# A change to a kernel

A Trainium2 kernel in Tile for eight cores. Each change is traced through the code before it is run; then its result is given, and at the end why.

## The inputs

From the reference program:

~~~python
kernel_name = 'mk_xattn_seq_d1_seqx_r4_61881b'
~~~

The reference program's inputs, by name, type and shape, before any split over the cores:

~~~text
x: bfloat16 [8, 512, 320]
ctx_2048: bfloat16 [8, 1601, 512]
fside_Bx4x4_0: bfloat16 [8, 4, 4]
L0_xattn_w_q: bfloat16 [320, 320]
L0_xattn_w_k: bfloat16 [512, 320]
L0_xattn_w_v: bfloat16 [512, 320]
L0_xattn_w_k_ip: bfloat16 [512, 320]
L0_xattn_w_v_ip: bfloat16 [512, 320]
L0_xattn_w_out: bfloat16 [320, 320]
L0_xattn_b_out: bfloat16 [320]
~~~

## The kernel

This version passes the check below. Parts that the changes do not touch are left out, as marked.

~~~python
import numpy as np
import concourse.bass as bass
import concourse.tile as tile
from concourse import mybir
from concourse.libnrt import get_dma_mask_from_physical, logical_to_physical_core_id
from concourse.libnrt import PhysicalAddress
from concourse.masks import make_identity
BF = mybir.dt.bfloat16
F32 = mybir.dt.float32
ALU = mybir.AluOpType
ACTF = mybir.ActivationFunctionType
AX = mybir.AxisListType
H, DH, D, C = 20, 16, 320, 512
NQ, NK, NIP = 512, 1593, 8
NT = 12
KPAD = 1664
SHIFT = -20.0
LOW, HIGH = 1e-25, 1e30
TRI = [128, 128, 64]
STAGES = [[2 * k, 2 * k + 1] for k in range(6)]
REST = 6
def input_shard_spec():
    ax = ("core_a", "core_b", "hbm")
    return {
        "x": (ax, None, None),
        "ctx_2048": (ax, None, None),
        "fside_Bx4x4_0": (ax, None, None),
    }
def _constants():
    p = np.arange(128)
    c = np.zeros((128, 32), np.float32)
    c[:, 0:2] = ((p[:, None] % 32) // 16 == np.arange(2)).astype(np.float32)
    c[:, 4:12] = (p[:, None] // 16 == np.arange(8)).astype(np.float32)
    c[:, 12] = p % 32
    c[:, 13:17] = p[:, None] // 32 + 4 * np.arange(4)
    c[:, 17] = (p < 57).astype(np.float32)
    c[:, 18] = ((p >= 64) & (p < 121)).astype(np.float32)
    return c
def kernel(tc, ins, outs):
# ... lines 40 to 45 left out
    V, S, P, T = nc.vector, nc.scalar, nc.gpsimd, nc.tensor
    table = nc.inline_tensor(_constants(), name="consts_tab")
    from contextlib import ExitStack
    with ExitStack() as st:
        pool = st.enter_context(tc.tile_pool(name="keep", bufs=1))
        wpool = st.enter_context(tc.tile_pool(name="work", bufs=2))
        pst = ExitStack()
        ppool = pst.enter_context(tc.tile_pool(name="probs", bufs=29))
        ps_s = st.enter_context(tc.psum_pool(name="ps_s", bufs=2))
        ps_p = st.enter_context(tc.psum_pool(name="ps_p", bufs=2))
        PART = [(0, 0, 128), (1, 0, 128), (2, 0, 128), (3, 0, 64), (3, 64, 64)]
        every = [pool.tile([n, 7, D], BF, name=f"every{i}") for i, (_, _, n) in enumerate(PART)]
        rest = [pool.tile([128, D], BF, name=f"res{i}") for i in range(5)]
        res = [rest[i][lo:lo + n, :] for i, (_, lo, n) in enumerate(PART)]
        xi = pool.tile([128, D], F32, name="xi")
        cst = pool.tile([128, 32], F32, name="cst")
        ident = pool.tile([128, 128], BF, name="ident")
        xs = pool.tile([128, 4, D], BF, name="xs")
        cxg = [ppool.tile([128, 3, C], BF, name="cx", tag="pr") for _ in range(7)]
        cx = lambda t: cxg[t // 2][:, t % 2, :]
        zero = pool.tile([128, 512], BF, name="zero")
        wq_s = pool.tile([128, 3, 384], BF, name="wq_s")
        wk_s = pool.tile([128, 4, D], BF, name="wk_s")
        wv_s = pool.tile([128, 4, D], BF, name="wv_s")
        wki_s = pool.tile([128, 4, D], BF, name="wki_s")
        wvi_s = pool.tile([128, 4, D], BF, name="wvi_s")
        wo_s = pool.tile([128, 3, D], BF, name="wo_s")
        wo_p = pool.tile([128, 3, D], BF, name="wo_p")
        bo_s = pool.tile([128, D], BF, name="bo_s")
        bb_s = pool.tile([128, 16], BF, name="bb_s")
        def ctx_load(i):
            nc.sync.dma_start(out=cxg[i][:, 0:2, :], in_=ctx[0, i * 256:(i + 1) * 256, :].rearrange("(t p) c -> p t c", p=128))
# ... lines 78 to 96 left out
        xT = pool.tile([128, 3, NQ], BF, name="xT")
        QT = pool.tile([128, 3, NQ], BF, name="QT")
        QM = [pool.tile([128, 3, 2, 128], BF, name=f"QM{q}") for q in range(4)]
        cxT = pool.tile([128, 4, KPAD], BF, name="cxT")
        cipT = pool.tile([128, 4, NIP], BF, name="cipT")
        KT = pool.tile([128, 2, KPAD], BF, name="KT")
        KT2 = pool.tile([128, 3, 256], BF, name="KT2")
        KP = pool.tile([128, 3, 128], BF, name="KP")
        VA = pool.tile([128, 13, H, 32], BF, name="VA")
        xb = pool.tile([128, 4, D], F32, name="xb")
        on2 = [pool.tile([128, 3, 4, 32], BF, name=f"on{k}") for k in range(2)]
        warm = pool.tile([128, 1], F32, name="warm")
# ... lines 109 to 111 left out
        with tc.manual_schedule(engines={mybir.EngineType.PE, mybir.EngineType.Activation, mybir.EngineType.DVE}):
# ... lines 113 to 129 left out
            wt3 = ps_s.tile([128, 3, 512], F32, name="wt", tag="sc")
            wt = wt3[:, 0, :]
            def heat(n):
                for _ in range(n):
                    T.matmul(wt, lhsT=zero[:, 0:128], rhs=zero[:], start=True, stop=True)
            def x_T(t, n, pt=None):
                if pt is None:
                    pt = ps_p.tile([128, 3, 2, 128], BF, name="pt", tag="pp")
                for k in range(n):
                    for c in range(3):
                        T.transpose(pt[0:TRI[c], c, k, :], xs[:, t + k, c * 128:c * 128 + TRI[c]], ident[:])
                w = n * 128
                V.tensor_copy(out=xT[:, 0:2, t * 128:t * 128 + w], in_=pt[:, 0:2, 0:n, :].rearrange("p c k q -> p c (k q)"))
                V.tensor_copy(out=xT[0:64, 2, t * 128:t * 128 + w], in_=pt[0:64, 2, 0:n, :].rearrange("p k q -> p (k q)"))
            def ctx_T(t, early=False):
                pt = ps_p.tile([128, 2, 4, 128], BF, name="pt", tag="pp")
# ... lines 146 to 152 left out
                for k in range(2):
                    if early and k:
                        pt = ps_p.tile([128, 2, 4, 128], BF, name="pt", tag="pp")
                    if t == 2 and k:
                        pt2, pt = pt, ps_p.tile([128, 2, 4, 128], BF, name="pt", tag="pp")
# ... lines 158 to 168 left out
            def q_proj(g, lo, hi, pq=None):
                n, early = hi - lo, lo == 0 and g < 2
                if pq is None:
                    pq = ps_p.tile([128, 512], F32, name="pq", tag="pp")
                for c in range(3):
                    T.matmul(pq[:, 0:n], lhsT=wq_s[0:TRI[c], c, g * 128:(g + 1) * 128], rhs=xT[0:TRI[c], c, lo:hi], start=c == 0, stop=c == 2)
                if lo == 0:
                    masks(0, g, pq[:, 0:128])
                if early:
                    S.activation(out=QT[:, g, lo:hi], in_=pq[:, 0:n], func=ACTF.Copy)
                else:
                    V.tensor_copy(out=QT[:, g, lo:hi], in_=pq[:, 0:n])
            def masks(qb, g, src=None):
                if src is None:
                    src = QT[:, g, qb * 128:(qb + 1) * 128]
                for hb in range(2):
                    V.tensor_scalar(out=QM[qb][:, g, hb, :], in0=src,
                                    scalar1=cst[:, hb:hb + 1], scalar2=None, op0=ALU.mult)
            def k_proj(s, g, pk=None):
                lo, n, m = s * 256, 256 if s < REST else 128, 128 if g < 2 else 64
                if pk is None:
                    pk = ps_p.tile([128, 512], F32, name="pk", tag="pp")
                for c in range(4):
                    T.matmul(pk[0:m, 0:n], lhsT=wk_s[:, c, g * 128:g * 128 + m], rhs=cxT[:, c, lo:lo + n], start=c == 0, stop=c == 3)
                if g < 2:
                    V.tensor_copy(out=KT[:, g, lo:lo + n], in_=pk[:, 0:n])
                if s == REST:
                    for r in range(m // 32):
                        V.tensor_copy(out=KP[32 * r:32 * r + 32, g, 64 * (r % 2):64 * (r % 2) + 64], in_=pk[32 * r:32 * r + 32, 0:64])
            def k_pair(i):
                pk = ps_p.tile([128, 512], F32, name="pk", tag="pp")
                for c in range(4):
                    for o in range(2):
                        T.matmul(pk[64 * o:64 * o + 64, 0:256], lhsT=wk_s[:, c, 256:320], rhs=cxT[:, c, (4 * i + 2 * o) * 128:(4 * i + 2 * o + 2) * 128],
                                 start=c == 0, stop=c == 3, skip_group_check=True, tile_position=(0, 64 * o))
                V.tensor_copy(out=KT2[:, i, :], in_=pk[:, 0:256])
            def v_proj(t):
                pv = ps_p.tile([128, D], F32, name="pv", tag="pp")
                for c in range(4):
                    T.matmul(pv[:], lhsT=cxT[:, c, t * 128:(t + 1) * 128], rhs=wv_s[:, c, :], start=c == 0, stop=c == 3)
                V.tensor_copy(out=VA[:, t, :, 0:16], in_=pv[:].rearrange("p (h d) -> p h d", h=H))
                if t == NT:
                    va = VA[:, t, :, :].rearrange("p (u k b) d -> p u k b d", k=2, b=2)
                    for k in range(2):
                        V.tensor_scalar(out=va[:, :, k, :, :], in0=va[:, :, k, :, :],
                                        scalar1=cst[:, 17 + k:18 + k], scalar2=None, op0=ALU.mult)
# ... lines 215 to 232 left out
            for qb in range(4):
                banks += bank_list(qb)
            chunks = []
            k = 0
            while k < len(banks):
                n = 3
                chunks.append(list(range(k, min(k + n, len(banks)))))
                k += n
            where = {}
            def s_mm(ci, ch):
                n = len(ch)
                ps = ps_s.tile([128, 3, 2, 256], F32, name="sc", tag="sc")
                pr = ppool.tile([128, 3, 4, 128], BF, name="pr", tag="pr")
                order = [(banks[b][j][3] < NT, j, i) for j in range(2) for i, b in enumerate(ch)]
                for _, j, i in sorted(order):
                    for qb, g, r, t, *hf in [banks[ch[i]][j]]:
                        if hf:
                            rows, h = slice(32 * r, 32 * r + 32), hf[0]
                            for k in range(2):
                                T.matmul(ps[:, i, j, 128 * k:128 * k + 128].rearrange("p (h q) -> p h q", h=2), lhsT=KT2[rows, t // 4, 128 * k:128 * k + 128],
                                         rhs=QM[qb][rows, g, :, 64 * h:64 * h + 64], start=True, stop=True, tile_position=(rows.start, 0))
                            continue
                        if t == NT:
                            rows = slice(32 * r, 32 * r + 64)
                            lhsT = KP[rows, g, :]
                        else:
                            rows = slice(32 * r, 32 * r + 32)
                            lhsT = KT[rows, g, t * 128:(t + 1) * 128] if g < 2 else KT2[rows, t // 4, t % 2 * 128:t % 2 * 128 + 128]
                        T.matmul(ps[:, i, j, :], lhsT=lhsT, rhs=QM[qb][rows, g, :, :].rearrange("p h q -> p (h q)"), start=True, stop=True,
                                 tile_position=(rows.start, 0))
                S.activation(out=pr[:, 0:n, :, :].rearrange("p n h q -> p n (h q)"), in_=ps[:, 0:n, :, :].rearrange("p n j q -> p n (j q)"),
                             func=ACTF.Exp, bias=SHIFT, scale=0.25)
                for i, b in enumerate(ch):
                    where[b] = (pr, i, ci)
            acc = {}
            seen = set()
            def av(bs, kind):
                for j in range(2):
                    todo = []
                    for b, jj, h in bs:
                        if jj != j:
                            continue
                        pr, i, _ = where[b]
                        qb, g, r, t, *hf = banks[b][j]
                        for rr in ((r, r + 1) if t == NT else (r,)):
                            for hb in range(2):
                                head = 8 * g + 2 * (rr % 2 if g == 2 else rr) + hb
                                if hf:
                                    for k in range(2):
                                        todo.append((head, t + k, pr[:, i, 2 * j + k, 64 * hb:64 * hb + 64]))
                                elif h is None:
                                    todo.append((head, t, pr[:, i, 2 * j + hb, :]))
                                else:
                                    todo.append((head, t, pr[:, i, 2 * j + hb, 64 * h:64 * h + 64]))
                    if todo and len(todo[0][2].shape) and any(len(banks[b][0]) == 5 for b, _, _ in bs):
                        todo.sort(key=lambda x: x[1] % 2)
                    for head, t, rhs in todo:
                        u, hh = head // 4, head % 4
                        if (qb, kind) not in acc:
                            acc[qb, kind] = ps_p.tile([128, 1 if kind else 4, 128 if kind < 2 else 64], F32, name="acc", tag="pp")
                        a, col = acc[qb, kind], u % 4
                        key = (qb, kind, hh)
                        T.matmul(a[32 * hh:32 * hh + 32, col, :], lhsT=VA[:, t, head, :], rhs=rhs,
                                 start=key not in seen, stop=True, skip_group_check=True, tile_position=(0, 32 * hh))
                        seen.add(key)
            PI = pool.tile([128, 2, NQ], BF, name="PI")
            VWo = pool.tile([128, 2, D], BF, name="VWo")
            bdk = pool.tile([128, 3, 8, NIP], BF, name="bdk")
            bdv = pool.tile([128, 3, 8, NIP], BF, name="bdv")
            sip = pool.tile([128, 4, H, NIP], F32, name="sip")
            mx = pool.tile([128, 4, H], F32, name="mx")
            pn = pool.tile([128, 4, H, NIP], BF, name="pn")
            mk = pool.tile([128, 4, 8], F32, name="mk")
            def ip_kv(w, bd):
                if True:
                    pk = ps_p.tile([128, 3, NIP], F32, name="pki", tag="pp")
                    for g in range(3):
                        for c in range(4):
                            T.matmul(pk[0:TRI[g], g, :], lhsT=w[:, c, g * 128:g * 128 + TRI[g]], rhs=cipT[:, c, :],
                                     start=c == 0, stop=c == 3)
                    for g in range(3):
                        n = TRI[g]
                        V.tensor_tensor(out=bd[0:n, g, :, :], in0=pk[0:n, g, :].unsqueeze(1).broadcast_to([n, 8, NIP]),
                                        in1=cst[0:n, 4:12].unsqueeze(2).broadcast_to([n, 8, NIP]), op=ALU.mult)
            bx = pool.tile([128, 4, 4], F32, name="bx")
            inx = pool.tile([128, 4], F32, name="inx")
            tmp = pool.tile([128, 4], F32, name="tmp4")
            iny = pool.tile([128, 4, 4], F32, name="iny")
            tm2 = pool.tile([128, 4, 4], F32, name="tm2")
            anyb = pool.tile([128, 4], F32, name="anyb")
            def ip_mask(k):
                yb = cst[:, 13:17].unsqueeze(2).broadcast_to([128, 4, 4])
                if k == 0:
                    P.tensor_copy(out=bx[:], in_=bb_s[:].rearrange("p (m c) -> p m c", m=4))
                    V.tensor_scalar(out=bx[:, :, 0:3:2], in0=bx[:, :, 0:3:2], scalar1=31.0, scalar2=None, op0=ALU.mult)
                    V.tensor_scalar(out=bx[:, :, 1:4:2], in0=bx[:, :, 1:4:2], scalar1=15.0, scalar2=None, op0=ALU.mult)
                elif k == 1:
                    V.tensor_scalar(out=inx[:], in0=bx[:, :, 0], scalar1=cst[:, 12:13], scalar2=None, op0=ALU.is_le)
                    V.tensor_scalar(out=tmp[:], in0=bx[:, :, 2], scalar1=cst[:, 12:13], scalar2=None, op0=ALU.is_ge)
                    P.tensor_tensor(out=inx[:], in0=inx[:], in1=tmp[:], op=ALU.mult)
                elif k == 2:
                    V.tensor_tensor(out=iny[:], in0=yb, in1=bx[:, :, 1].unsqueeze(1).broadcast_to([128, 4, 4]), op=ALU.is_ge)
                    V.tensor_tensor(out=tm2[:], in0=yb, in1=bx[:, :, 3].unsqueeze(1).broadcast_to([128, 4, 4]), op=ALU.is_le)
                    P.tensor_tensor(out=iny[:], in0=iny[:], in1=tm2[:], op=ALU.mult)
                    P.tensor_tensor(out=iny[:], in0=iny[:], in1=inx[:].unsqueeze(1).broadcast_to([128, 4, 4]), op=ALU.mult)
                else:
                    V.tensor_reduce(out=anyb[:], in_=iny[:], axis=AX.X, op=ALU.max)
                    V.tensor_scalar(out=mk[:, :, 0:4], in0=anyb[:].unsqueeze(2).broadcast_to([128, 4, 4]), scalar1=-10000.0, scalar2=None, op0=ALU.mult)
                    V.tensor_scalar(out=mk[:, :, 4:8], in0=iny[:], scalar1=10000.0, scalar2=-10000.0, op0=ALU.mult, op1=ALU.add)
            def ip_score(qb):
                pi = ps_p.tile([128, H, NIP], F32, name="pi", tag="pp")
                for g in range(3):
                    n = TRI[g]
                    T.matmul(pi[:, 8 * g:8 * g + n // 16, :].rearrange("p h j -> p (h j)"), lhsT=QT[0:n, g, qb * 128:(qb + 1) * 128],
                             rhs=bdk[0:n, g, 0:n // 16, :].rearrange("p h j -> p (h j)"), start=True, stop=True)
                V.scalar_tensor_tensor(out=sip[:, qb, :, :], in0=pi[:], scalar=0.25,
                                       in1=mk[:, qb, :].unsqueeze(1).broadcast_to([128, H, NIP]), op0=ALU.mult, op1=ALU.add)
            def ip_max(qb):
                V.tensor_reduce(out=mx[:, qb, :], in_=sip[:, qb], axis=AX.X, op=ALU.max)
                P.tensor_tensor(out=sip[:, qb], in0=sip[:, qb], in1=mx[:, qb, :].unsqueeze(2).broadcast_to([128, H, NIP]), op=ALU.subtract)
            def ip_exp():
                S.activation(out=sip[:], in_=sip[:], func=ACTF.Exp)
            def ip_norm(qb):
                V.tensor_reduce(out=mx[:, qb, :], in_=sip[:, qb], axis=AX.X, op=ALU.add)
                V.reciprocal(out=mx[:, qb, :], in_=mx[:, qb, :])
                P.tensor_tensor(out=pn[:, qb], in0=sip[:, qb], in1=mx[:, qb, :].unsqueeze(2).broadcast_to([128, H, NIP]), op=ALU.mult)
            def ip_T(c, n):
                pt = ps_p.tile([128, 512], BF, name="pt", tag="pp")
                for qb in range(4):
                    T.transpose(pt[0:n, qb * 128:(qb + 1) * 128],
                                pn[:, qb, 16 * c:16 * c + n // 8, :].rearrange("p h j -> p (h j)"), ident[:])
                V.tensor_copy(out=PI[0:n, c, :], in_=pt[0:n, :])
            def ip_vwo(g):
                n = TRI[g]
                o, m = ((0, 64), (64, 64), (0, 32))[g]
                pw = ps_p.tile([128, D], F32, name="pw", tag="pp")
                T.matmul(pw[o:o + m, :], lhsT=bdv[0:n, g, 0:n // 16, :].rearrange("p h j -> p (h j)"), rhs=wo_s[0:n, g, :], start=True, stop=True)
                V.tensor_copy(out=VWo[o:o + m, g // 2, :], in_=pw[o:o + m, :])
            def xb_add():
                for t in range(4):
                    P.tensor_tensor(out=xb[:, t, :], in0=xs[:, t, :], in1=bo_s[:], op=ALU.add)
            oTs = {}
            us = {}
            lall = pool.tile([128, 4, 20], F32, name="lall")
            fmine = pool.tile([1, 16], F32, name="fmine")
            fall = pool.tile([1, 8, 16], F32, name="fall")
            fbad = pool.tile([1, 1], mybir.dt.int32, name="fbad")
            ones = pool.tile([128, 1], BF, name="ones")
            P.memset(ones[:], 1.0)
            P.memset(fmine[:], 1.0)
            pos = {}
            def normalize(on, u, rl):
                V.tensor_tensor(out=on, in0=u[:, :, :, 0:16], in1=rl.broadcast_to(list(u.shape[:3]) + [16]), op=ALU.mult)
            def fin_a(qb, last):
                if qb not in us:
                    us[qb] = wpool.tile([128, 5, 4, 32], F32, name="u")
                    oTs[qb] = wpool.tile([128, 3, 128], BF, name="oT")
                u, oT, on = us[qb], oTs[qb], on2[qb % 2]
                lo, hi = (4, 5) if last else (0, 4)
                V.transpose(u[:, lo:hi, :, :].rearrange("p u a d -> p (u a d)"), acc[qb, last][:].rearrange("p u q -> p (u q)"))
                rl = wpool.tile([128, 5, 4, 1], F32, name="rl")
                V.reciprocal(out=rl[:, lo:hi], in_=u[:, lo:hi, :, 16:17])
                for k in range(1 if last else 2):
                    normalize(on[:, lo // 2:(hi + 1) // 2, :, 16 * k:16 * k + 16], u[:, lo + k:hi:2], rl[:, lo + k:hi:2])
                V.tensor_copy(out=lall[:, qb, lo * 4:hi * 4], in_=u[:, lo:hi, :, 16])
                lo, hi = (2, 3) if last else (0, 2)
                V.transpose(oT[:, lo:hi, :].rearrange("p u q -> p (u q)"), on[:, lo:hi].rearrange("p u a d -> p (u a d)"))
            def fin_half(h):
                u, oT, on = us[3], oTs[3], on2[1]
                a = slice(2 * h, 2 * h + 2)
                V.transpose(u[:, 4, a, :].rearrange("p a d -> p (a d)"), acc[3, 2 + h][:, 0, :])
                rl = wpool.tile([128, 5, 4, 1], F32, name="rl")
                V.reciprocal(out=rl[:, 4:5, a], in_=u[:, 4:5, a, 16:17])
                normalize(on[:, 2:3, a, 0:16], u[:, 4:5, a, :], rl[:, 4:5, a])
                V.transpose(oT[:, 2, 64 * h:64 * h + 64], on[:, 2, a, :].rearrange("p a d -> p (a d)"))
            def fin_step(i, k):
                qb = PART[i][0]
                if k == 0 or i == 3 and k == 2:
                    pos[i] = ps_p.tile([128, D], F32, name="po", tag="pp")
                po = pos[i]
                qs = slice(qb * 128, qb * 128 + 128)
                if k < 2:
                    m = (128, 32)[k]
                    T.matmul(po[:], lhsT=PI[0:m, k, qs], rhs=VWo[0:m, k, :], start=k == 0, stop=i == 3 and k == 1)
                    if i == 3 and k == 1:
                        V.tensor_tensor(out=xi[:], in0=po[:], in1=xb[:, 3, :], op=ALU.add)
                elif i < 3 or k < 4:
                    T.matmul(po[:], lhsT=oTs[qb][:, k - 2, :], rhs=wo_p[:, k - 2, :], start=i == 3 and k == 2, stop=k == (4 if i < 3 else 3))
                else:
                    out_half(0)
                if i < 3 and k == 4:
                    V.tensor_tensor(out=res[i], in0=po[:], in1=xb[:, qb, :], op=ALU.add)
            def out_half(h):
                o = slice(64 * h, 64 * h + 64)
                po = pos[3][o, :]
                T.matmul(po, lhsT=oTs[3][:, 2, o], rhs=wo_p[:, 2, :], start=False, stop=True, skip_group_check=True, tile_position=(0, 64 * h))
                V.tensor_tensor(out=res[3 + h], in0=po, in1=xi[o, :], op=ALU.add)
            oks = [pool.tile([128, 1], F32, name=f"ok{k}") for k in range(2)]
            def check(src, k):
                n = src.shape[1]
                cl = wpool.tile([128, 76], F32, name="cl")
                V.tensor_scalar(out=cl[:, 0:n], in0=src, scalar1=LOW, scalar2=HIGH, op0=ALU.max, op1=ALU.min)
                V.tensor_tensor(out=cl[:, 0:n], in0=cl[:, 0:n], in1=src, op=ALU.is_equal)
                V.tensor_reduce(out=oks[k][:], in_=cl[:, 0:n], axis=AX.X, op=ALU.min)
            lflat = lall[:].rearrange("p a h -> p (a h)")
            def fin_last():
                fin_half(1)
                check(us[3][:, 4, :, 16], 1)
                okb = wpool.tile([128, 1], BF, name="okb")
                V.tensor_tensor(out=okb[:], in0=oks[0][:], in1=oks[1][:], op=ALU.mult)
                out_half(1)
                pc = ps_p.tile([1, 1], F32, name="pc", tag="pp")
                T.matmul(pc[:], lhsT=okb[:], rhs=ones[:], start=True, stop=True)
                V.tensor_scalar(out=fmine[:, 0:1], in0=pc[:], scalar1=127.5, scalar2=None, op0=ALU.is_ge)
                send(4)
            cst_ = ExitStack()
            cc = cst_.enter_context(tc.collective(replica_groups=[list(range(8))], shared_outs=[e[:] for e in every] + [fall[:]], sems=6))
            def send(i):
                qb, lo, n = PART[i]
                ev = every[i]
                recv = cc.sems[i]
                for arm in tc.SwitchCoreId([mybir.EngineType.Pool, mybir.EngineType.SP], n=128):
                    r = arm.logical % 8
                    dst = logical_to_physical_core_id(arm.logical - r, 0, trn_type="TRN2")
                    pa = PhysicalAddress.from_phys(dst, node_id=0)
                    if r:
                        mask = get_dma_mask_from_physical(int(arm) % 128, dst)
                        cc.remote_dma(ev[:, r - 1, :], res[i], remote_sem=recv, pid=pa.pnc, routing_id=pa.rid, dma_engine_mask=mask)
                    else:
                        if i == 0:
                            cc.wait_entry_barrier(synchronizes=[])
                        nsem = sum(get_dma_mask_from_physical(logical_to_physical_core_id(arm.logical + k, 0, trn_type="TRN2"),
                                                              int(arm) % 128).bit_count() for k in range(1, 8))
                        nc.sync.dma_start(out=every_out[lo:lo + n, qb, 0, :], in_=res[i])
                        cc.wait_inc(recv, nsem, acquire=[ev[:]])
                        nc.sync.dma_start(out=every_out[lo:lo + n, qb, 1:8, :], in_=ev[:])
            jobs = {}
            def J(name, cols, dve, deps, fn, *a, pp=True, arr=0):
                jobs[name] = (cols, dve, deps.split(), pp, arr, fn, a)
            ARR = {2: 14200, 4: 15000, 6: 15800, 8: 16600, 10: 17400, 12: 17600}
# ... lines 473 to 485 left out
            for g in range(3):
                J(f"q{g}r", 384, 198, "x1", q_proj, g, 128, 256)
                J(f"q{g}s", 768, 331, "x2", q_proj, g, 256, 512)
                for qb in range(1, 4):
                    J(f"m{qb}{g}", 0, 330, f"q{g}r" if qb == 1 else f"q{g}s", masks, qb, g, pp=False)
            for k in range(4):
                J(f"ipm{k}", 0, 450 if k == 3 else 250, f"ipm{k - 1}" if k else "", ip_mask, k, pp=False, arr=40000)
            J("xb", 0, 0, "", xb_add, pp=False, arr=40000)
            J("ipk", 500, 405, "c12", ip_kv, wki_s, bdk, arr=26000)
            J("ipv", 500, 405, "c12", ip_kv, wvi_s, bdv, arr=27000)
            for qb in range(4):
                J(f"ips{qb}", 250, 235, "ipk ipm3 m02 " + ("q0s q1s q2s" if qb > 1 else "q0r q1r q2r"), ip_score, qb)
                J(f"ipx{qb}", 0, 250, f"ips{qb}", ip_max, qb, pp=False)
            for g in range(3):
                J(f"ipw{g}", 320, 398, "ipv", ip_vwo, g, arr=30000)
            J("ipe", 0, 0, "ipx0 ipx1 ipx2 ipx3", ip_exp, pp=False)
            for qb in range(4):
                J(f"ipn{qb}", 0, 500, "ipe", ip_norm, qb, pp=False)
            J("ipt0", 512, 331, "ipn0 ipn1 ipn2 ipn3", ip_T, 0, 128)
            J("ipt1", 512, 331, "ipn0 ipn1 ipn2 ipn3", ip_T, 1, 32)
            IP = "ipt0 ipt1 ipw0 ipw1 ipw2 xb"
            heat(4)
            et = ps_s.tile([128, 3, 1024], BF, name="et", tag="sc")
            x_T(0, 1, et[:, 2, 0:768].rearrange("p (c k q) -> p c k q", c=3, k=2))
            ctx_T(0, True)
            heat(1)
            q_proj(0, 0, 128, wt3[:, 1, :])
            k_proj(0, 0)
            pk1 = ps_s.tile([128, 3, 512], F32, name="pk1", tag="sc")
            q_proj(1, 0, 128)
            k_proj(0, 1, pk1[:, 0, :])
            def needs(b):
                r = set()
                for qb, g, _, t, *_ in banks[b]:
                    r.add(f"k{t // 4}p" if g == 2 and t < NT else f"k{t // 2}{g}")
                    r.add(f"m{qb}{g}")
                return r
# ... lines 523 to 528 left out
                def flat(lst, h=None):
                    return [(b, j, h) for b, js in lst for j in js if h is None or len(banks[b][j]) == 4 or banks[b][j][4] == h]
# ... lines 531 to 540 left out
            def a_cols(g):
                n = 0
                for b, j, h in g:
                    sl = banks[b][j]
                    n += (128 if sl[3] == NT else 64) // (2 if h is not None and len(sl) == 4 else 1)
                return n
            nch = len(chunks)
            SEM_PD, SEM_DP, SEM_AP, SEM_PA, SWITCH, EXP = 200, 100, 174, 200, 109, 1331
            GO, HOLD, SLOTS = 24, 24, 28
# ... lines 550 to 552 left out
            TICK = 3413.0
            banks_pp = [14550.0, 15100.0]
            held = {}
            due = {n: 52.0 for n in jobs}
            for n in IP.split():
                due[n] = 56.0
            for k in range(nch):
                for b in chunks[k]:
                    for n in needs(b):
                        due[n] = min(due.get(n, 99), k)
            gdue = [min(b // 3 for b, _, _ in g[0]) + HOLD for g in groups]
            for k, (g, *_) in enumerate(groups):
                for b, j, _ in g:
                    n = f"v{banks[b][j][3]}"
                    due[n] = min(due[n], gdue[k] - 1)
            for _ in range(6):
                for n, job in jobs.items():
                    for d in job[2]:
                        if d in due:
                            due[d] = min(due[d], due[n] - (job[0] / 1.95 + job[1] + 400) / 1331)
            exp_end = []
            left = [0] * nch
            for g in groups:
                for b, _, _ in g[0]:
                    left[b // 3] += 1
            INF = 1e12
            def cyc(t):
                k = int(t // TICK)
                if tick.get(k - 1, 0) < 3060 and t > 17066:
                    return 1 / 1.2
                return 1 / 1.95
            def s_cols(ch):
                n = {}
                for b in ch:
                    for qb, g, r, t, *_ in banks[b]:
                        n[t == NT, r] = n.get((t == NT, r), 0) + 256
                a, b = [max([v for k, v in n.items() if k[0] == x], default=0) for x in (False, True)]
                w = sum(v * (2 if k[0] else 1) / 4 for k, v in n.items())
                return a + b + (200 if a and b else 0), w
            def pe(mode, cols, start, weight):
                t = max(clock["t"], start) + (SWITCH if mode != clock["mode"] else 0)
                end = t + cols * cyc(t)
                k = int(t // TICK)
                tick[k] = tick.get(k, 0) + weight
                clock["t"], clock["mode"] = end, mode
                return end
            def dve(cost, start):
                clock["dve"] = max(clock["dve"], start) + cost
                return clock["dve"]
            def freed():
                return sum(1 for c in range(len(exp_end)) if left[c] == 0)
            def cx_held():
                n = 0
                for i in range(7):
                    n += f"c{2 * i}" not in ready
                return n
            def pp_time():
                return min(banks_pp)
            def pp_take(until):
                i = banks_pp.index(min(banks_pp))
                banks_pp[i] = until
                return i
            ngrp = 0
            outs_left = [0, 1, 2, 3]
            URGENT = 0
            steps = [0] * 4
            TOTAL = [5, 5, 5, 5]
            closed = set()
            half = {}
            while len(exp_end) < nch or ngrp < len(groups) or jobs or steps != TOTAL:
                now = clock["t"]
                c = len(exp_end)
                s_ok = c < nch and all(n in ready for b in chunks[c] for n in needs(b)) and c - freed() + cx_held() < SLOTS
                if s_ok:
                    rs = max([ready[n] + SEM_DP for b in chunks[c] for n in needs(b)] + ([exp_end[c - 2] + SEM_AP] if c > 1 else []))
                    sc, sw = s_cols(chunks[c])
                    sdur = sc * cyc(now) + SWITCH
                    limit = max(rs, (exp_end[c - 1] if c else 0) - SEM_PA - sdur) + 60
                    if rs <= now:
                        s_mm(c, chunks[c])
                        end = pe("S", sc, rs, sw)
                        exp_end.append(max(exp_end[-1] if c else 0, end + SEM_PA) + EXP * len(chunks[c]) / 3)
                        continue
                else:
                    rs, limit = INF, INF
                t0 = (exp_end[-1] if c else now + EXP) - EXP * c
                sw_f = SWITCH if clock["mode"] != "F" else 0
                sw_a = SWITCH if clock["mode"] != "A" else 0
                cand = []
                for name, job in jobs.items():
                    if all(d in ready for d in job[2]):
                        e = max([now, job[4]] + [ready[d] + SEM_DP for d in job[2]])
                        if job[3]:
                            e = max(e, pp_time() + SEM_DP)
                        if name == "ipe" and e > now:
                            continue
                        cand.append((e, "job", name, job[0] * cyc(now) + (sw_f if job[0] else 0), due[name]))
                for i in range(4):
                    k, qb = steps[i], PART[i][0]
                    if k == TOTAL[i]:
                        continue
                    if k < 2:
                        ok = (("fb", qb) in held if i < 3 else c >= nch - 16) and all(n in ready for n in IP.split())
                        e = max([now] + ([pp_time() + SEM_DP] if k == 0 else []) + [ready.get(n, 0) + SEM_DP for n in IP.split()])
                    else:
                        key = ("fa" if i == 3 and k < 4 else "fb", qb)
                        ok = key in held and ((3, 2) in closed or i < 3)
                        e = max(now, held.get(key, 0) + SEM_DP, pp_time() + SEM_DP if i == 3 and k == 2 else 0)
                    if ok:
                        cand.append((e, "out", i, 320 * cyc(now) + sw_f, c))
                    break
                if ngrp < len(groups):
                    g, qb, kind, first, end = groups[ngrp]
                    cs = [b // 3 for b, _, _ in g]
                    vs = {f"v{banks[b][j][3]}" for b, j, _ in g}
                    acols = a_cols(g)
                    go = ngrp or c - freed() + cx_held() >= GO
                    if end and kind == 3 and steps[3] < 5:
                        go = False
                    if go and max(cs) < c and all(v in ready for v in vs):
                        e = max([now] + [exp_end[k] + SEM_AP for k in cs] + [ready[v] + SEM_DP for v in vs])
                        if first:
                            e = max(e, pp_time() + SEM_DP)
                        cand.append((e, "av", None, acols * cyc(now) + sw_a, gdue[ngrp]))
                cand.sort(key=lambda x: x[4])
                late = lambda x: t0 + EXP * x[4] - now - x[3] < URGENT
                pick = None
                for x in cand:
                    if x[0] <= now + 20 and (now + x[3] <= limit or late(x)):
                        pick = x
                        break
                if pick is None:
                    nxt = [x[0] for x in cand if x[0] > now and (x[0] + x[3] <= limit or late(x))] + [rs]
                    if min(nxt) >= INF:
                        nxt = [x[0] for x in cand]
                        assert nxt, (c, ngrp, list(jobs)[:2], clock, banks_pp)
                    t = max(min(nxt), now + 1)
                    clock["t"] = t
                    continue
                _, kind, item, _, _ = pick
                if kind == "job":
                    name = item
                    cols, dc, deps, pp, arr, fn, a = jobs.pop(item)
                    fn(*a)
                    end = pe("F", cols, now, cols) if cols else now
                    if name == "ipe":
                        exp_end[-1] += 627
                        ready[name] = exp_end[-1]
                        continue
                    fin = dve(dc, end + SEM_PD) if dc else end
                    if pp:
                        pp_take(fin)
                    if name.startswith("ipm") or name.startswith("ipx") or name.startswith("ipn"):
                        fin += 600
                    ready[name] = fin
                elif kind == "av":
                    g, qb, kind, first, end = groups[ngrp]
                    ngrp += 1
                    if first:
                        held["acc", qb, kind] = pp_take(INF)
                    cols = a_cols(g)
                    fin = pe("A", cols, now, cols)
                    for b, _, _ in g:
                        left[b // 3] -= 1
                    av(g, kind)
                    if end:
                        closed.add((qb, kind))
                        start = max(clock["dve"], fin + SEM_PD)
                        if kind == 3:
                            fin_last()
                            continue
                        if kind == 2:
                            fin_half(0)
                        else:
                            fin_a(qb, kind)
                        banks_pp[held["acc", qb, kind]] = start + (598, 198, 140)[kind]
                        held["fb" if kind else "fa", qb] = dve((1900, 1000, 850)[kind], fin + SEM_PD)
                        if kind == 2:
                            check(lflat[:, 0:76], 0)
                            dve(600, 0)
                else:
                    k = steps[item]
                    steps[item] += 1
                    fin_step(item, k)
                    end = pe("F", 320, now, 320)
                    if k == 0 or item == 3 and k == 2:
                        half[item] = pp_take(INF)
                    if item == 3 and k == 1:
                        banks_pp[half[item]] = dve(402, end + SEM_PD)
                    if k == 4:
                        t = dve(402, end + SEM_PD)
                        banks_pp[half[item]] = t if item < 3 else INF
                        send(item)
        cc.remote_dma_broadcast_einops(fall[:], fmine[:], remote_sem=cc.sems[5], repeat="R p f -> S p R f")
        cc.wait_inc(cc.sems[5], 16, acquire=[fall[:]])
        cst_.close()
        fmin = wpool.tile([1, 1], F32, name="fmin")
        V.tensor_reduce(out=fmin[:], in_=fall[:].rearrange("p r f -> p (r f)"), axis=AX.X, op=ALU.min)
        V.tensor_scalar(out=fbad[:], in0=fmin[:], scalar1=0.5, scalar2=None, op0=ALU.is_lt)
        bad = nc.values_load(fbad[0:1, 0:1], min_val=0, max_val=1, skip_runtime_bounds_check_because="a comparison gives 0 or 1")
        pst.close()
        with tc.If(bad > 0, preferred_fallthrough_block=False), ExitStack() as sst:
            fkeep = sst.enter_context(tc.tile_pool(name="slow1", bufs=1))
            fpool = sst.enter_context(tc.tile_pool(name="slow", bufs=2))
            rall = fkeep.tile([128, 4, D], BF, name="rall")
            KU = fkeep.tile([128, 5, NK], BF, name="KU")
            QU = fkeep.tile([128, 5, NQ], BF, name="QU")
            cu = fkeep.tile([128, H], F32, name="cu")
# ... lines 761 to 771 left out
            with tc.For_i(0, 4, 1) as qi:
                pist = fpool.tile([128, 2, 128], BF, name="pist")
                V.tensor_copy(out=pist[:, 0, :], in_=PI[:, 0, bass.ds(qi * 128, 128)])
                V.tensor_copy(out=pist[0:32, 1, :], in_=PI[0:32, 1, bass.ds(qi * 128, 128)])
                onq = fpool.tile([128, H, DH], BF, name="onq")
                with tc.For_i(0, 5, 1) as ui:
                  ku = fpool.tile([128, NK], BF, name="ku")
                  V.tensor_copy(out=ku[:], in_=KU[:, bass.ds(ui, 1), :].rearrange("p a k -> p (a k)"))
                  qu = fpool.tile([128, 128], BF, name="qu")
                  V.tensor_copy(out=qu[:], in_=QU[:, bass.ds(ui, 1), bass.ds(qi * 128, 128)].rearrange("p a k -> p (a k)"))
                  with tc.For_i(0, 4, 1) as ki:
                    hh = ui * 4 + ki
                    cc1 = fpool.tile([128, 1], F32, name="cc1")
                    V.tensor_copy(out=cc1[:], in_=cu[:, bass.ds(hh, 1)])
                    vh = fpool.tile([128, 13, 32], BF, name="vh")
                    V.tensor_copy(out=vh[:], in_=VA[:, :, bass.ds(hh, 1), :].rearrange("p t a d -> p t (a d)"))
                    qm = fpool.tile([128, 128], BF, name="qm")
                    V.tensor_scalar(out=qm[:], in0=qu[:], scalar1=cc1[:], scalar2=None, op0=ALU.mult)
                    sa = ps_s.tile([128, 3, 512], F32, name="sa", tag="sc")
                    for j in range(3):
                        T.matmul(sa[:, j, :], lhsT=qm[:], rhs=ku[:, j * 512:(j + 1) * 512], start=True, stop=True)
                    sb = ps_s.tile([128, 3, 512], F32, name="sb", tag="sc")
                    T.matmul(sb[:, 0, 0:57], lhsT=qm[:], rhs=ku[:, 1536:1593], start=True, stop=True)
                    m2 = fpool.tile([128, 2], F32, name="m2")
                    V.tensor_reduce(out=m2[:, 0:1], in_=sa[:].rearrange("p a k -> p (a k)"), axis=AX.X, op=ALU.max)
                    V.tensor_reduce(out=m2[:, 1:2], in_=sb[:, 0, 0:57], axis=AX.X, op=ALU.max)
                    mb = fpool.tile([128, 1], F32, name="mb")
                    V.tensor_reduce(out=mb[:], in_=m2[:], axis=AX.X, op=ALU.max)
                    V.tensor_scalar(out=mb[:], in0=mb[:], scalar1=-0.25, scalar2=None, op0=ALU.mult)
                    pa = fpool.tile([128, 12, 128], BF, name="pa")
                    pb = fpool.tile([128, 128], BF, name="pb")
# ... lines 803 to 806 left out
                    pT = fpool.tile([128, 12, 128], BF, name="pT")
                    pT2 = fpool.tile([128, 128], BF, name="pT2")
                    for lo, hi in ((0, 6), (6, 13)):
                        tp = ps_p.tile([128, 7, 128], BF, name="tp", tag="pp")
                        for t in range(lo, hi):
                            T.transpose(tp[:, t - lo, :], pa[:, t, :] if t < NT else pb[:], ident[:])
                        V.tensor_copy(out=pT[:, lo:min(hi, NT), :], in_=tp[:, 0:min(hi, NT) - lo, :])
                        if hi > NT:
                            V.tensor_copy(out=pT2[:], in_=tp[:, NT - lo, :])
                    oa = ps_p.tile([128, 32], F32, name="oa", tag="pp")
                    for t in range(13):
                        T.matmul(oa[:], lhsT=pT[:, t, :] if t < NT else pT2[:], rhs=vh[:, t, :], start=t == 0, stop=t == NT)
                    r1 = fpool.tile([128, 1], F32, name="r1")
                    V.reciprocal(out=r1[:], in_=oa[:, 16:17])
                    V.tensor_scalar(out=onq[:, bass.ds(hh, 1), :].rearrange("p a d -> p (a d)"), in0=oa[:, 0:16], scalar1=r1[:], scalar2=None, op0=ALU.mult)
                tp = ps_p.tile([128, 3, 128], BF, name="tp2", tag="pp")
# ... lines 823 to 825 left out
                oq = fpool.tile([128, 3, 128], BF, name="oq")
                V.tensor_copy(out=oq[:, 0:2, :], in_=tp[:, 0:2, :])
                V.tensor_copy(out=oq[0:64, 2, :], in_=tp[0:64, 2, :])
                po = ps_p.tile([128, D], F32, name="pq2", tag="pp")
# ... lines 830 to 836 left out
            allr = [fkeep.tile([128, 8, D], BF, name=f"allr{q}") for q in range(4)]
# ... lines 838 to 844 left out
~~~

## The check

Each version is built for the chip and then run in the instruction-level simulator with its race detector on. The run must end, and the outputs must be finite and agree with the reference within bounds. A version can fail by a data race, a semaphore race, a deadlock, NaN or inf, wrong values, a read of memory that it has not written, or a refusal by the build. The simulator fills memory that was never written with NaN and refuses most reads of bytes that still belong to an earlier tile. Tile gives a tile its slot at its first write; tiles of one tag take their slots in the order in which the code first writes them, while other ready work may be reordered; a deadlock over slots is found when the kernel is built.

## Change 1, to the kernel above

~~~diff
--- before.py
+++ after.py
@@ -260,6 +260,8 @@
                             lhsT = KT[rows, g, t * 128:(t + 1) * 128] if g < 2 else KT2[rows, t // 4, t % 2 * 128:t % 2 * 128 + 128]
                         T.matmul(ps[:, i, j, :], lhsT=lhsT, rhs=QM[qb][rows, g, :, :].rearrange("p h q -> p (h q)"), start=True, stop=True,
                                  tile_position=(rows.start, 0))
+                if ci == len(chunks) - 1:
+                    out_main(ps[:, 1, :, :].rearrange("p j q -> p (j q)")[:, 0:D])
                 S.activation(out=pr[:, 0:n, :, :].rearrange("p n h q -> p n (h q)"), in_=ps[:, 0:n, :, :].rearrange("p n j q -> p n (j q)"),
                              func=ACTF.Exp, bias=SHIFT, scale=0.25)
                 for i, b in enumerate(ch):
@@ -407,7 +409,7 @@
                 V.transpose(oT[:, 2, 64 * h:64 * h + 64], on[:, 2, a, :].rearrange("p a d -> p (a d)"))
             def fin_step(i, k):
                 qb = PART[i][0]
-                if k == 0 or i == 3 and k == 2:
+                if k == 0:
                     pos[i] = ps_p.tile([128, D], F32, name="po", tag="pp")
                 po = pos[i]
                 qs = slice(qb * 128, qb * 128 + 128)
@@ -416,17 +418,18 @@
                     T.matmul(po[:], lhsT=PI[0:m, k, qs], rhs=VWo[0:m, k, :], start=k == 0, stop=i == 3 and k == 1)
                     if i == 3 and k == 1:
                         V.tensor_tensor(out=xi[:], in0=po[:], in1=xb[:, 3, :], op=ALU.add)
-                elif i < 3 or k < 4:
-                    T.matmul(po[:], lhsT=oTs[qb][:, k - 2, :], rhs=wo_p[:, k - 2, :], start=i == 3 and k == 2, stop=k == (4 if i < 3 else 3))
                 else:
-                    out_half(0)
-                if i < 3 and k == 4:
+                    T.matmul(po[:], lhsT=oTs[qb][:, k - 2, :], rhs=wo_p[:, k - 2, :], start=False, stop=k == 4)
+                if k == 4:
                     V.tensor_tensor(out=res[i], in0=po[:], in1=xb[:, qb, :], op=ALU.add)
+            def out_main(po):
+                pos[3] = po
+                for u in range(2):
+                    T.matmul(po, lhsT=oTs[3][:, u, :], rhs=wo_p[:, u, :], start=u == 0, stop=u == 1)
             def out_half(h):
                 o = slice(64 * h, 64 * h + 64)
-                po = pos[3][o, :]
-                T.matmul(po, lhsT=oTs[3][:, 2, o], rhs=wo_p[:, 2, :], start=False, stop=True, skip_group_check=True, tile_position=(0, 64 * h))
-                V.tensor_tensor(out=res[3 + h], in0=po, in1=xi[o, :], op=ALU.add)
+                T.matmul(pos[3][o, :], lhsT=oTs[3][:, 2, o], rhs=wo_p[:, 2, :], start=False, stop=True, skip_group_check=True, tile_position=(0, 64 * h))
+                (V if h else P).tensor_tensor(out=res[3 + h], in0=pos[3][o, :], in1=xi[o, :], op=ALU.add)
             oks = [pool.tile([128, 1], F32, name=f"ok{k}") for k in range(2)]
             def check(src, k):
                 n = src.shape[1]
@@ -437,6 +440,8 @@
             lflat = lall[:].rearrange("p a h -> p (a h)")
             def fin_last():
                 fin_half(1)
+                out_half(0)
+                send(3)
                 check(us[3][:, 4, :, 16], 1)
                 okb = wpool.tile([128, 1], BF, name="okb")
                 V.tensor_tensor(out=okb[:], in0=oks[0][:], in1=oks[1][:], op=ALU.mult)
@@ -616,8 +621,7 @@
             outs_left = [0, 1, 2, 3]
             URGENT = 0
             steps = [0] * 4
-            TOTAL = [5, 5, 5, 5]
-            closed = set()
+            TOTAL = [5, 5, 5, 2]
             half = {}
             while len(exp_end) < nch or ngrp < len(groups) or jobs or steps != TOTAL:
                 now = clock["t"]
@@ -628,7 +632,7 @@
                     sc, sw = s_cols(chunks[c])
                     sdur = sc * cyc(now) + SWITCH
                     limit = max(rs, (exp_end[c - 1] if c else 0) - SEM_PA - sdur) + 60
-                    if rs <= now:
+                    if rs <= now and (c < nch - 1 or ("fa", 3) in held):
                         s_mm(c, chunks[c])
                         end = pe("S", sc, rs, sw)
                         exp_end.append(max(exp_end[-1] if c else 0, end + SEM_PA) + EXP * len(chunks[c]) / 3)
@@ -655,9 +659,8 @@
                         ok = (("fb", qb) in held if i < 3 else c >= nch - 16) and all(n in ready for n in IP.split())
                         e = max([now] + ([pp_time() + SEM_DP] if k == 0 else []) + [ready.get(n, 0) + SEM_DP for n in IP.split()])
                     else:
-                        key = ("fa" if i == 3 and k < 4 else "fb", qb)
-                        ok = key in held and ((3, 2) in closed or i < 3)
-                        e = max(now, held.get(key, 0) + SEM_DP, pp_time() + SEM_DP if i == 3 and k == 2 else 0)
+                        ok = True
+                        e = max(now, held["fb", qb] + SEM_DP)
                     if ok:
                         cand.append((e, "out", i, 320 * cyc(now) + sw_f, c))
                     break
@@ -667,7 +670,7 @@
                     vs = {f"v{banks[b][j][3]}" for b, j, _ in g}
                     acols = a_cols(g)
                     go = ngrp or c - freed() + cx_held() >= GO
-                    if end and kind == 3 and steps[3] < 5:
+                    if end and kind == 3 and steps[3] < 2:
                         go = False
                     if go and max(cs) < c and all(v in ready for v in vs):
                         e = max([now] + [exp_end[k] + SEM_AP for k in cs] + [ready[v] + SEM_DP for v in vs])
@@ -716,7 +719,6 @@
                         left[b // 3] -= 1
                     av(g, kind)
                     if end:
-                        closed.add((qb, kind))
                         start = max(clock["dve"], fin + SEM_PD)
                         if kind == 3:
                             fin_last()
@@ -735,13 +737,13 @@
                     steps[item] += 1
                     fin_step(item, k)
                     end = pe("F", 320, now, 320)
-                    if k == 0 or item == 3 and k == 2:
+                    if k == 0:
                         half[item] = pp_take(INF)
                     if item == 3 and k == 1:
                         banks_pp[half[item]] = dve(402, end + SEM_PD)
                     if k == 4:
                         t = dve(402, end + SEM_PD)
-                        banks_pp[half[item]] = t if item < 3 else INF
+                        banks_pp[half[item]] = t
                         send(item)
         cc.remote_dma_broadcast_einops(fall[:], fmine[:], remote_sem=cc.sems[5], repeat="R p f -> S p R f")
         cc.wait_inc(cc.sems[5], 16, acquire=[fall[:]])
~~~

### Trace

1. The hunks, in order.
   - `s_mm`: on the last chunk it calls `out_main` with `ps[:, 1, :, :]` flattened and cut to 320 columns. This is plane 1 of a tag "sc" PSUM tile.
   - `fin_step`, first line: part 3 no longer takes a second "pp" tile at k == 2.
   - `fin_step`, tail, with the new `out_main` and altered `out_half`: part 3's projection of u = 0, 1 moves to `out_main`. The add of `out_half(0)` moves from V to P. Buffers: `pos[3]`, `oTs[3]`, `wo_p`, `xi`, `res[3]`, `res[4]`.
   - `fin_last`: calls `out_half(0)` and `send(3)` (semaphore `cc.sems[3]`) before the check.
   - `TOTAL` becomes [5, 5, 5, 2] and `closed` goes.
   - The last chunk waits for `("fa", 3) in held`.
   - The candidate test for k >= 2 becomes `ok = True` with `held["fb", qb]`.
   - The kind 3 gate uses 2 in place of 5.
   - `closed.add` goes.
   - The `half` and `banks_pp` bookkeeping loses its part 3 cases at k == 2 and k == 4.

2. Plane 1 of the last chunk. `ps` is `[128, 3, 2, 256]` F32, so each plane is 512 fp32 = 2048 bytes, one bank, and `[:, 0:D]` is 320 columns = 1280 bytes inside it. Does the Exp of that chunk read the same plane? It reads `ps[:, 0:n]` with `n = len(ch)`. Chunks take three banks each, so the last one has 1, 2 or 3. With n = 1 the Exp reads plane 0 only and plane 1 is free; with n of 2 or 3 `out_main` would overwrite scores before the Exp. The count comes from `bank_list`, which is partly left out, so this stays undecided and the verdict does not rest on it.

3. PSUM space. "sc" has 2 slots of 3 banks and "pp" has 2 slots of 1 bank: 8 banks in all. The change adds no tile and takes one "pp" tile away. The last "sc" tile is held until `out_half(1)`. Does a later "sc" tile need it sooner? The printed later ones are `sa` and `sb` in the slow path, after `bad` is loaded, which follows `fin_last`. No slot cycle appears.

4. Operands of `out_main`: `oTs[3][:, u, :]` for u = 0 and 1, and `wo_p`. `oTs[3]` planes 0:2 are written by `fin_a(3, 0)` through `V.transpose(oT[:, lo:hi, :]...)` with lo, hi = 0, 2. That call is followed by `held["fb" if kind else "fa", qb] = ...`, which sets `("fa", 3)`. The last chunk is issued only with `("fa", 3) in held`, so the writer precedes the reader in code order, and `oTs[3]` exists as a key.

5. Can the scheduler starve on that gate? While the last chunk is blocked, the candidates are jobs, outs and av groups. Group (3, 0) needs its own chunks to be done (`max(cs) < c`). If one of its banks lay in the last chunk the assert would fire. The order of the groups is in the left-out lines, so it is not decidable here. When `s_ok` is true and rs <= now but the gate fails, `limit` stays finite and `nxt` contains rs. Then `t = max(min(nxt), now + 1)` advances by at least one, and the loop goes on until candidates fit; with rs in the past `limit` can sit below `now`, so only `late(x)` could let a candidate in. With URGENT 0, `late` becomes true once now + x[3] exceeds `t0 + EXP * x[4]`; t0 is fixed once c stops growing, so a candidate with a finite due time becomes late as now grows. The loop progresses.

6. `pos[3]` by name. `fin_step(3, 0)` sets `pos[3]` to a "pp" tile, and `out_main` later rebinds it to the `ps` plane. What if `out_main` comes first? Part 3's first two steps are candidates from `c >= nch - 16`, but only after parts 0, 1 and 2 are complete, because of the `break`. Nothing printed forces them ahead of the last chunk. This is a possible wrong-value path, dependent on the cost model's order; both bindings of `pos[3]` are PSUM tiles in any case.

7. Accumulation in plane 1. `out_main` has `start=u == 0`, so u = 0 clears the bits of that bank over all 128 partitions, and u = 1 adds. `out_half(h)` writes 64 partitions with `start=False` and adds onto set bits. Partitions 0:64 and 64:128 are different quadrants, so h = 0 does not touch the state of h = 1. Plane 0 is another bank. The sum is the intended one when n = 1.

8. `out_half(0)` in `fin_last`. It needs `oTs[3][:, 2, 0:64]`, written by `fin_half(0)` when kind 2 closes; the kind 3 group is expected after it. `xi` is written at `fin_step(3, 1)`, and the gate `end and kind == 3 and steps[3] < 2` keeps `fin_last` behind it. The reads are covered.

9. The add itself: `(V if h else P).tensor_tensor(out=res[3 + h], in0=pos[3][o, :], in1=xi[o, :], op=ALU.add)`. For h = 0 the engine is P, and `V, S, P, T = nc.vector, nc.scalar, nc.gpsimd, nc.tensor` makes P the GpSimd engine. Operand by operand: `res[3]` is `rest[3][0:64, :]`, in SBUF from `pool`. `xi[0:64, :]` is SBUF. `in0` is `pos[3][0:64, :]`. Is that in PSUM? `out_main(po)` assigns `pos[3] = po`, and `po` is a view of `ps`, allocated by `ps_s.tile(...)`, with `ps_s = st.enter_context(tc.psum_pool(name="ps_s", bufs=2))`. So in0 is PSUM memory. The Trainium skill's page "PSUM — Partial Sum Buffer" says GpSimd can neither read nor write PSUM, and that a GpSimd operation with a PSUM operand fails the compiler back end's verifier. The engine is named outright here, not left to `nc.any`, so nothing reroutes it.

10. Is that call surely traced? `fin_last` runs when the kind 3 group ends, and the while condition requires `ngrp` to reach `len(groups)`. `fin_last` calls `out_half(0)` unconditionally after `fin_half(1)`. The printed GpSimd calls elsewhere, such as `xb_add`, `ip_max`, `ip_norm` and the `P.tensor_tensor` lines of `ip_mask`, take SBUF tiles: `xs`, `bo_s`, `sip`, `mx`, `iny`, `inx`. In the version before, both halves' adds ran on V. The illegal operand is new with this hunk.

11. Remaining places. `send(3)` in `fin_last` comes after `out_half(0)` has written `res[3]`, and precedes `send(4)`, so parts are sent in order 0 to 4 provided 0 to 2 went out earlier; `steps[3] >= 2` implies the three earlier parts reached 5 and sent. Each send uses its own `cc.sems[i]`. With `ok = True` for k >= 2, `held["fb", qb]` exists because k = 0 for i < 3 demanded `("fb", qb) in held`, and part 3 never reaches k = 2 with TOTAL 2. No key error follows.

12. Weighing. The undecided items (size of the last chunk, rebinding order of `pos[3]`) could show in values at run time. The GpSimd read of PSUM is certain on every schedule and is met while the kernel is being built, before any simulation. The forecast is that the build refuses the instruction from `out_half(0)`.

Verdict before the run: the build refuses it (chance of passing: 3 in 100).

### Result

The version was refused by the build.

~~~text
ValueError: I-3193 (InstTensorTensor): ins[0], tensor 'sc_3105', is in PSUM, which the Pool engine (nc.gpsimd) cannot read or write, and the compiler refuses it. Issue this instruction on nc.vector or nc.scalar, or give it a tensor in SBUF
~~~

## Why change 1 failed

Another version passed the same check. Against the failing version (the hunks that bear on the fault; 5 others are left out):

~~~diff
--- before.py
+++ after.py
@@ -260,8 +260,6 @@
                             lhsT = KT[rows, g, t * 128:(t + 1) * 128] if g < 2 else KT2[rows, t // 4, t % 2 * 128:t % 2 * 128 + 128]
                         T.matmul(ps[:, i, j, :], lhsT=lhsT, rhs=QM[qb][rows, g, :, :].rearrange("p h q -> p (h q)"), start=True, stop=True,
                                  tile_position=(rows.start, 0))
-                if ci == len(chunks) - 1:
-                    out_main(ps[:, 1, :, :].rearrange("p j q -> p (j q)")[:, 0:D])
                 S.activation(out=pr[:, 0:n, :, :].rearrange("p n h q -> p n (h q)"), in_=ps[:, 0:n, :, :].rearrange("p n j q -> p n (j q)"),
                              func=ACTF.Exp, bias=SHIFT, scale=0.25)
                 for i, b in enumerate(ch):
@@ -419,17 +417,15 @@
                     if i == 3 and k == 1:
                         V.tensor_tensor(out=xi[:], in0=po[:], in1=xb[:, 3, :], op=ALU.add)
                 else:
-                    T.matmul(po[:], lhsT=oTs[qb][:, k - 2, :], rhs=wo_p[:, k - 2, :], start=False, stop=k == 4)
+                    if i == 3 and k == 2:
+                        po = pos[3] = ps_s.tile([128, 3, 512], F32, name="pf", tag="sc")[:, 0, 0:D]
+                    T.matmul(po if i == 3 else po[:], lhsT=oTs[qb][:, k - 2, :], rhs=wo_p[:, k - 2, :], start=i == 3 and k == 2, stop=k == (4 if i < 3 else 3))
                 if k == 4:
                     V.tensor_tensor(out=res[i], in0=po[:], in1=xb[:, qb, :], op=ALU.add)
-            def out_main(po):
-                pos[3] = po
-                for u in range(2):
-                    T.matmul(po, lhsT=oTs[3][:, u, :], rhs=wo_p[:, u, :], start=u == 0, stop=u == 1)
             def out_half(h):
                 o = slice(64 * h, 64 * h + 64)
                 T.matmul(pos[3][o, :], lhsT=oTs[3][:, 2, o], rhs=wo_p[:, 2, :], start=False, stop=True, skip_group_check=True, tile_position=(0, 64 * h))
-                (V if h else P).tensor_tensor(out=res[3 + h], in0=pos[3][o, :], in1=xi[o, :], op=ALU.add)
+                V.tensor_tensor(out=res[3 + h], in0=pos[3][o, :], in1=xi[o, :], op=ALU.add)
             oks = [pool.tile([128, 1], F32, name=f"ok{k}") for k in range(2)]
             def check(src, k):
                 n = src.shape[1]
~~~

The refusal names the first input of a TensorTensor instruction on the Pool engine, a tensor called `sc_3105` in PSUM. The line is in `out_half`: `(V if h else P).tensor_tensor(out=res[3 + h], in0=pos[3][o, :], in1=xi[o, :], op=ALU.add)`. With h = 0 the engine is `P`, which is `nc.gpsimd`. In the refused version `out_main` is called from `s_mm` with a slice of `ps`, and `pos[3] = po` stores that view. `ps` comes from `ps_s.tile(..., name="sc", tag="sc")`, a PSUM pool, which fits the tensor name in the message. The other two operands, `res[3]` and `xi`, are SBUF tiles. `fin_last` calls `out_half(0)` without any condition, so the instruction is always issued.

The deciding rule is in the message, and the PSUM page of the Trainium skill gives the same one: GpSimd can neither read nor write PSUM.

In the passing version the line reads `V.tensor_tensor(out=res[3 + h], in0=pos[3][o, :], ...)`. `pos[3]` is still a PSUM view there, from a tile named "pf", so the change of engine alone removes this refusal. It is a real cure, since VectorE may take one PSUM input. The move of the projection out of `s_mm` was not needed to lift it.

On a chip. The build refuses this version, so no program exists and nothing reaches a chip.

The trace in hindsight. The forecast was right, by the real cause. Step 9 decided it: it traced `pos[3]` back to `ps_s` operand by operand, and step 10 showed the call is unconditional.

Step 6 holds: the last chunk's gate, `("fa", 3) in held`, does not order part 3's first steps. The message narrows its doubt: the tensor is an "sc" tile, so `out_main` bound `pos[3]` after `fin_step(3, 0)` did. Whether it also came before `fin_step(3, 1)`, which reads `po = pos[i]`, stays open.

Step 5 rested on the left-out group order, and step 2 on the size of the last chunk. The message settles the first: an "sc" tile in `pos[3]` means that the last chunk passed its gate and that `fin_last` was reached. Step 5 is false in "the assert would fire": while `s_ok` is true and only the gate fails, `rs` is finite, so `min(nxt) >= INF` does not hold, and with no candidate the loop would spin without end. The size of the last chunk stays open, and no run shows the values. The passing version drops `out_main`, so the doubt of step 2 does not arise there.

To carry over. When a change moves an elementwise operation to GpSimd, trace each operand through its Python rebindings to the pool that allocated it; one PSUM operand is enough for a refusal.
